# A change to a kernel

A Trainium2 kernel in raw Bass. Each change is traced through the code before it is run; then its result is given, and at the end why.

## The inputs

The reference program's inputs, by name, type and shape:

~~~text
x: float32 [4, 512, 256]
cond_256: float32 [4, 64]
L0_cond_Wqkv: float32 [768, 256]
L0_cond_bqkv: float32 [768]
L0_cond_Wout: float32 [256, 256]
L0_cond_bout: float32 [256]
L0_cond_Wc1: float32 [256, 320]
L0_cond_bc1: float32 [256]
L0_cond_Wc2: float32 [16, 256]
L0_cond_bc2: float32 [16]
L0_cond_We1: float32 [256, 64]
L0_cond_be1: float32 [256]
L0_cond_We2: float32 [256, 256]
L0_cond_be2: float32 [256]
L0_cond_ln_g: float32 [256]
L0_cond_ln_b: float32 [256]
L1_cond_q_right: float32 [4, 64]
L1_cond_spectral_gate: float32 [1, 1, 1, 64]
~~~

## The kernel

This version passes the check below. Parts that the changes do not touch are left out, as marked.

~~~python
from contextlib import ExitStack
import concourse.bass as bass
from concourse import mybir
ALU = mybir.AluOpType
ACT = mybir.ActivationFunctionType
AX_X = mybir.AxisListType.X
F32 = mybir.dt.float32
F32R = mybir.dt.float32r
P = 128
B, S, E = 4, 512, 256
H, HD, CD = 16, 16, 64
KT = E // P
IT = S // P
HG = 4
G = H // HG
GF = HG * HD
VW = 32
# ... lines 18 to 22 left out
MAX_ROW = TERMS * HD
HALF = P // 2
PAIRS = H // 2
K_LO, Q_LO = 0, 2
PER = G * IT * 2
# ... lines 28 to 31 left out
def pair_of(s):
    b, r = divmod(s, PER)
    return b, r // GS, s % IT, r % GS // IT
def step_of(b, g, j, pp):
# ... lines 36 to 43 stand in the diff
TWICE = tuple(s for s, n in enumerate(FIRST_TILES) if n == 2)
def smax_at(s):
    if s < len(FIRST_TILES):
        u = AHEAD + sum(FIRST_TILES[:s])
        return range(u, u + FIRST_TILES[s])
    return range(s + LEAD, min(s + LEAD + 1, STEPS))
# ... lines 50 to 95 stand in the diff
        k = job_bank(job)
# ... lines 97 to 109 stand in the diff
W64_E1, W64_C1, W64_COND, W64_QR, W64_GATE, W64_QUAT, W64_SIGN, W64_END = 0, 256, 512, 516, 520, 521, 553, 585
# ... lines 111 to 113 left out
         [(-1, 2), (1, 3), (1, 0), (-1, 1)], [(-1, 3), (-1, 2), (1, 1), (1, 0)]]
# ... lines 115 to 129 stand in the diff
        wc2 = sb("wc2", [P, KT, VW])
        c64 = sb("c64", [CD, W64_END])
        row = sb("row", [P, ROW_END])
        frow = sb("frow", [B, FROW_END])
        col = sb("col", [P, COL_END])
        pe_tab = sb("pe_tab", [P, S])
# ... lines 136 to 143 stand in the diff
        stack = sb("stack", [P, 2, PAIRS, S], F32R)
        vals = sb("vals", [P, IT, H, VW])
        hT = sb("hT", [P, KT, S])
        zs = sb("zs", [P, P])
        ez = sb("ez", [P, IT, H])
        coh = sb("coh", [P, IT, H])
# ... lines 150 to 175 left out
        fexp = sb("fexp", [B, S])
        fpair = sb("fpair", [B, P])
# ... lines 178 to 184 stand in the diff
        def rows_of(b, n):
# ... lines 186 to 190 left out
        st_all = ctx.enter_context(nc.psum_tensor("st_ps", [P, 2, S], F32))
        o_ps = ctx.enter_context(nc.psum_tensor("o_ps", [P, S], F32))
        job_ps = [ctx.enter_context(nc.psum_tensor(f"job_ps{i}", [P, S], F32)) for i in range(2)] + [o_ps]
# ... lines 194 to 202 left out
        ld_col, ld_wqk, ld_wvc, ld_w64, ld_row = map(
            sem, ("ld_col", "ld_wqk", "ld_wvc", "ld_w64", "ld_row"))
        ld_frow = sem("ld_frow")
        ld_we2, ld_wc2, ld_ident, ld_pe, ld_wo = map(sem, ("ld_we2", "ld_wc2", "ld_ident", "ld_pe", "ld_wo"))
        ld_ones, ld_dbias = sem("ld_ones"), sem("ld_dbias")
        ld_wdir = [sem(f"ld_wdir{pp}") for pp in range(2)]
        ld_x, ld_tok = sem("ld_x"), sem("ld_tok")
# ... lines 210 to 215 stand in the diff
            sem, ("qk_f_done", "qk_hi_done", "qk_lo_done", "qk_written"))
        stack_loaded = [sem(f"stack_loaded{g}") for g in range(G)]
        ones_filled, warm_set = sem("ones_filled"), sem("warm_set")
        smax_filled, smax_reduced = sem("smax_filled"), sem("smax_reduced")
        max_rows_done, max_loaded = sem("max_rows_done"), sem("max_loaded")
        st_filled, exp_done, av_done, o_raw_done = map(sem, ("st_filled", "exp_done", "av_done", "o_raw_done"))
        v_new_done, v_ready, v_blank = sem("v_new_done"), sem("v_ready"), sem("v_blank")
        v_pairs_done, v_sum_done = sem("v_pairs_done"), sem("v_sum_done")
        h_ready, zs_done, ez_done, coh_done = map(sem, ("h_ready", "zs_done", "ez_done", "coh_done"))
        last_out_filled = sem("last_out_filled")
        norm_step, fvec_done, oT_ready = sem("norm_step"), sem("fvec_done"), sem("oT_ready")
        y_done, out_ready = sem("y_done"), sem("out_ready")
        out_stored = [sem(f"out_stored{n}") for n in range(2)]
        pool_step = sem("pool_step")
        map_spread, amap_done, wf_done = sem("map_spread"), sem("amap_done"), sem("wf_done")
        hE_done, fld_done, fpair_done, frecip_done = map(sem, ("hE_done", "fld_done", "fpair_done", "frecip_done"))
        fdev_done, fsq_done = sem("fdev_done"), sem("fsq_done")
        fpairT_done, fmax_done, fexp_done, fatt_done = map(
            sem, ("fpairT_done", "fmax_done", "fexp_done", "fatt_done"))
        fa_written, fa_loaded = sem("fa_written"), sem("fa_loaded")
        QK = ("q0", "k0", "q1", "k1")
        def read_out(job, b):
            n = int(job[-1]) if job[-1].isdigit() else 0
            if job in QK:
                return qk_f_done, 4 * b + QK.index(job) + 1
            for beside, r in with_maxima(b).items():
                if job == f"max{r}":
                    return {"z": zs_done, "zT": ez_done, "field": fvec_done}[beside], b + 1
            return {
                "v": (v_new_done, 2 * b + n + 1), "max": (max_rows_done, BP * b + n + 1),
                "coh": (h_ready, KT * b + n + 1), "z": (zs_done, b + 1),
                "tokens": (norm_step, 3 * (G * b + n) + 3), "back": (oT_ready, KT * b + n + 1),
                "out": (out_ready, IT * b + n + 1), "cond": (hE_done, 4), "field_pre": (fld_done, 1),
                "amap": (amap_done, n + 1), "field_pair": (fpairT_done, 1), "field_logits": (fexp_done, 1),
            }[job.rstrip("01234567")]
        def job_due(job, b, s):
            return JOB_AT.get((job, b)) == s
        def filled(eng, job, b):
            eng.wait_ge(job_filled[JOB_BANK[job, b]], filled_before((job, b)) + 1)
            return job_ps[JOB_BANK[job, b]]
        block = ctx.enter_context(nc.Block())
# ... lines 257 to 263 stand in the diff
            sp.wait_ge(ld_x_first[0], 16)
# ... lines 265 to 281 stand in the diff
            def write_hi(b, n, side):
                if b:
                    for g in (2 * n, 2 * n + 1):
                        wait(sp, stack_loaded[g], 32 * (b if g else b - 1))
# ... lines 286 to 294 left out
            def read_stack(b, g):
                wait(sp, st_filled, 2 * (PER * (b - 1) + GS * (g + 1)) if b else 0)
                sp.wait_ge(qk_written, 64 * (2 * b + g // 2 + 1))
                for a in range(2):
                    first = g % 2 * HG + 2 * a
                    src = scratch[g // 2].rearrange("a t (r h) s -> (t r) a h s", h=P // HD)
                    sp.dma_start(stack[a * HALF:a * HALF + MAX_ROW, :, 2 * g:2 * g + 2, :].bitcast(F32),
                                 src[:, :, first:first + 2, :]).then_inc(stack_loaded[g], 16)
            def load_maxima(p):
                sp.wait_ge(max_rows_done, p + 1)
                wait(sp, st_filled, 2 * IT * (p - BP + 1))
                for a in range(2):
                    at = a * HALF + MAX_ROW
                    sp.dma_start(stack[at:at + 1, 0, p % BP, :].bitcast(F32).rearrange("o (i p) -> o i p", p=P),
                                 max_rows[a * IT:(a + 1) * IT, :].bitcast(F32)).then_inc(max_loaded, 16)
            def load_field(b):
                wait(sp, oT_ready, KT * b)
                sp.dma_start(fa_now[:, :], fa_rows[b:b + 1].to_broadcast([P, S])).then_inc(fa_loaded, 16)
            def store(b, half):
                sp.wait_ge(out_ready, IT * b + 2 * half + 2)
# ... lines 315 to 320 stand in the diff
            load_maxima(0)
            sp.wait_ge(ld_ones, 16)
            for a in range(2):
                at = a * HALF + MAX_ROW
                sp.dma_start(stack[at:at + 1, 1, GP:PAIRS].bitcast(F32),
                             ones_copy.rearrange("o (n s) -> o n s", s=S)).then_inc(ones_filled, 16)
# ... lines 327 to 330 left out
            load_x(1)
            sp.dma_start(wc2[:, :, :], wc2T.rearrange("(k p) n -> p k n", p=P)).then_inc(ld_wc2, 16)
            load_maxima(1)
            read_stack(0, 2)
# ... lines 335 to 347 stand in the diff
            write_lo(1, 0, 1)
# ... lines 349 to 355 left out
            write_lo(1, 1, 1)
            load_maxima(7)
            read_stack(1, 2)
# ... lines 359 to 364 stand in the diff
                more = b < B - 1
                load_maxima(BP * b + 1)
                read_stack(b, 3)
# ... lines 368 to 373 stand in the diff
                    write_hi(b + 1, 0, 1)
# ... lines 375 to 386 stand in the diff
                    write_hi(b + 1, 1, 1)
                    write_lo(b + 1, 1, 1)
                load_maxima(BP * b + 5)
                if more:
# ... lines 391 to 393 left out
                if more:
                    read_stack(b + 1, 2)
                store(b - 1, 0)
                if not more:
# ... lines 398 to 403 stand in the diff
                sp.wait_ge(out_stored[n], 16 * B)
        @block.gpsimd
        def _(pool):
            count = [0]
            def chain(ins):
                ins.then_inc(pool_step, 1)
                count[0] += 1
# ... lines 411 to 421 stand in the diff
                pool.wait_ge(qk_f_done, 4 * b + 2 * n + side + 1)
# ... lines 423 to 432 left out
            def sum_values(b):
                pool.wait_ge(v_new_done, 2 * (b + 1))
                wait(pool, fvec_done, b)
                nc.gpsimd.tensor_tensor(v_sum[:, :, :], v_new[:, 0:2], v_new[:, 2:4], ALU.add).then_inc(v_pairs_done, 1)
                pool.wait_ge(v_pairs_done, b + 1)
                nc.gpsimd.tensor_tensor(v_sum[:, 0], v_sum[:, 0], v_sum[:, 1], ALU.add).then_inc(v_sum_done, 1)
            def values(b, g):
                pool.wait_ge(v_new_done, 2 * (b + 1))
                wait(pool, av_done, IT * (G * (b - 1) + g + 1) if b else 0)
                src = v_new[:, :, g * GF:(g + 1) * GF].rearrange("p i (h d) -> p i h d", h=HG)
                part = vals[:, :, g * HG:(g + 1) * HG]
                nc.gpsimd.tensor_tensor(part[:, :, :, 0:HD], src, part[:, :, :, HD:HD + 1]
                                        .to_broadcast([P, IT, HG, HD]), ALU.mult).then_inc(v_ready, 1)
# ... lines 446 to 457 left out
            def y_product(b, k):
                if k == 0:
                    wait(pool, out_stored[b % 2], 32 * (b // 2))
                dst, a, s = y_parts(y[:, b % 2], tmp, x_tok[:, :, :], IT)[k]
                chain(nc.gpsimd.tensor_tensor(dst, a, s, ALU.mult))
            def y_sum(b, k):
                ins = nc.gpsimd.tensor_tensor(y[:, b % 2], y[:, b % 2], tmp, ALU.add)
                if k == 3:
                    ins.then_inc(y_done, 1)
                    pool.wait_ge(y_done, b + 1)
                else:
                    chain(ins)
            nc.gpsimd.memset(vals[:, :, :, :], 0.0).then_inc(v_blank, 1)
            chain(nc.gpsimd.memset(n_half[:, :], -0.5))
# ... lines 472 to 481 stand in the diff
            q_T = c64[:, W64_COND:W64_GATE].rearrange("d (n c) -> d n c", n=2)
# ... lines 483 to 544 left out
            pool.wait_ge(ld_row, 16)
            for b in range(B):
                more = b + 1 < B
                if b and more:
# ... lines 549 to 591 stand in the diff
            def qk_first(n, side):
                ps = filled(act, QK[2 * n + side], 0)
                m = COL_BQK + 2 * side + n
                nc.scalar.activation(rows_of(0, n)[1][:, side, :], ps[:, :], ACT.Identity,
                                     bias=col[:, m:m + 1]).then_inc(qk_hi_done, 1)
                qk_plain(0, n, side)
            def qk_plain(b, n, side):
                ps = filled(act, QK[2 * n + side], b)[:, :]
                if b:
                    act.wait_ge(qk_lo_done, 4 * b + 2 * n + side - 1)
                m = COL_BQK + 2 * side + n
                nc.scalar.activation(rows_of(b, n)[0][:, side, :], ps, ACT.Identity,
                                     bias=col[:, m:m + 1]).then_inc(qk_f_done, 1)
            def max_row(b, r):
# ... lines 606 to 611 left out
                wait(act, max_loaded, 32 * p)
                nc.scalar.activation(max_rows[:, :], ps[0:2 * IT, 0:P], ACT.Copy, scale=-1.0).then_inc(max_rows_done, 1)
# ... lines 614 to 654 left out
            def exponentials(s):
                act.wait_ge(st_filled, 2 * (s + 1))
                if s >= RING:
                    b, g, j, _ = pair_of(s - RING)
                    act.wait_ge(av_done, IT * (G * b + g) + j + 1)
# ... lines 660 to 669 left out
            def read_jobs(s):
                for b in range(B):
# ... lines 672 to 676 left out
                    if job_due("field_pair", b, s):
                        field_turned()
                    if job_due("field_logits", b, s):
# ... lines 680 to 707 stand in the diff
            direct_high(1, 1)
            qk_first(1, 0)
            qk_first(1, 1)
# ... lines 711 to 724 left out
        def _(dve):
# ... lines 726 to 731 left out
            def values(b, half):
                ps = filled(dve, f"v{half}", b)
                if half == 0:
                    wait(dve, v_ready, G * b)
                    wait(dve, v_sum_done, b)
                if b == 0:
                    dve.wait_ge(ld_row, 16)
                nc.vector.tensor_tensor(
                    v_new[:, 2 * half:2 * half + 2, :], ps[:, :].rearrange("p (i e) -> p i e", i=2),
                    row[:, ROW_BV:ROW_BV + E].unsqueeze(1).to_broadcast([P, 2, E]), ALU.add).then_inc(v_new_done, 1)
# ... lines 742 to 776 left out
            def reduce_scores(u):
                b, g, pp, i = smax_of(u)
                for a in range(2):
                    v = 2 * u + a
                    at = a * IT + i
# ... lines 782 to 792 left out
            def read_jobs(s):
                for b in range(B):
# ... lines 795 to 806 left out
                    for i in range(IT):
                        if job_due(f"out{i}", b, s):
                            output(b, i)
                    for half in range(2):
                        if job_due(f"v{half}", b, s):
# ... lines 812 to 818 stand in the diff
            direct_low(0, 1)
# ... lines 820 to 838 left out
        def _(pe):
            def claim(job, b):
                if JOB_BEFORE[job, b] is None:
                    wait(pe, dir_lo_done, 3 if JOB_BANK[job, b] == 2 else 0)
# ... lines 843 to 879 stand in the diff
                    pe.wait_ge(warm_set, 1)
                c0 = (2 * pp + side) * P
                nc.tensor.matmul(direct_bank(pp, side), dbias[:, c0:c0 + P], warm[:, :], start=True, stop=False)
            def direct(pp, side, k):
# ... lines 884 to 887 left out
                c0 = (2 * pp + side) * P
                ins = nc.tensor.matmul(direct_bank(pp, side), w_dir[:, k, c0:c0 + P], x_raw[:, k, :], start=False,
                                       stop=(k == KT - 1))
                if k == KT - 1:
                    ins.then_inc(dir_filled, 1)
            def coherence_rows(b, ps):
                pe.wait_ge(h_ready, KT * (b + 1))
                if b == 0:
                    pe.wait_ge(ld_wc2, 16)
                for k in range(KT):
                    for i in range(IT):
                        ins = nc.tensor.matmul(ps[i * VW:(i + 1) * VW, :], wc2[:, k, :], hT[:, k, i * P:(i + 1) * P],
# ... lines 900 to 904 left out
            def field_out(b, ps):
                pe.wait_ge(v_sum_done, b + 1)
                for blk in range(KT):
                    ins = nc.tensor.matmul(ps[:, blk:blk + 1], v_sum[:, 0, blk * P:(blk + 1) * P],
                                           vals[:, 0, 0, HD:HD + 1], start=True, stop=True)
                return ins
            def maxima_rows(b, r):
                p = BP * b + r
                if p == 0:
                    pe.wait_ge(dir_lo_done, 2)
                    pe.wait_ge(ld_ident, 16)
                    ps, done = st_all[:, 1], maxA_filled
                else:
                    ps, done = claim(f"max{r}", b)
                pe.wait_ge(smax_reduced, 2 * IT * (p + 1))
                ins = nc.tensor.transpose(ps[0:2 * IT, 0:P], maxima[:, p % 4, :], ident[:, :])
# ... lines 921 to 980 left out
            def field_turned():
                ps, done = claim("field_pair", 0)
                pe.wait_ge(fpair_done, 1)
                nc.tensor.transpose(ps[:, 0:B], fpair[:, :], ident[0:B, 0:B]).then_inc(done, 1)
            def field_logits():
                ps, done = claim("field_logits", 0)
# ... lines 987 to 989 left out
            def scores_for_max(u):
                b, g, pp, i = smax_of(u)
                if b == 0 and g == 0:
                    pe.wait_ge(dir_lo_done, 2 * (pp + 1))
                elif u % GS == 0:
                    pe.wait_ge(stack_loaded[g], 32 * (b + 1 if g else b))
                wait(pe, smax_reduced, 2 * u + 2 - SMAX)
                for a in range(2):
                    at = a * HALF
                    nc.tensor.matmul(smax_all[:, (2 * u + a) % SMAX], stack[at:at + MAX_ROW, 0, 2 * g + pp, i * P:(i + 1) * P],
                                     stack[at:at + MAX_ROW, 1, 2 * g + pp, :],
                                     start=True, stop=True).then_inc(smax_filled, 1)
            def scores(s):
# ... lines 1003 to 1007 left out
                wait(pe, exp_done, st_before(s) + 1)
# ... lines 1009 to 1013 left out
                for a in range(2):
                    at = a * HALF
# ... lines 1016 to 1018 left out
            def weigh_values(n):
                b, g, j = n // (G * IT), n // IT % G, n % IT
                pe.wait_ge(exp_done, step_of(b, g, j, 1) + 1)
                if j == 0:
                    if n == 0:
                        pe.wait_ge(v_blank, 2)
                        pe.wait_ge(*read_out("v1", 0))
                    pe.wait_ge(v_ready, G * b + g + 1)
                    wait(pe, norm_step, 3 * (G * b + g))
                for h in range(HG):
                    a, pp = divmod(h, 2)
                    ins = nc.tensor.matmul(o_ps[h * VW:(h + 1) * VW, :], vals[:, j, HG * g + h, :],
# ... lines 1031 to 1040 stand in the diff
                        if job_due(f"max{r}", b, s):
                            maxima_rows(b, r)
                for b in range(B):
                    for g in range(G):
                        if job_due(f"tokens{g}", b, s):
                            by_tokens(b, g)
                    for blk in range(KT):
                        if job_due(f"back{blk}", b, s):
                            by_features(b, blk)
                if job_due("z", 0, s):
# ... lines 1051 to 1058 stand in the diff
                for n in range(2):
                    if job_due(f"amap{n}", 0, s):
                        map_rows(n)
                if job_due("field_pair", 0, s):
                    field_turned()
                if job_due("field_logits", 0, s):
                    field_logits()
                for b in range(B):
# ... lines 1067 to 1089 stand in the diff
            pe.wait_ge(dir_lo_done, 1)
            direct_bias_rows(1, 1)
# ... lines 1092 to 1111 stand in the diff
                jobs(s)
                if s in LAST_OUT_STEPS:
                    last_output(LAST_OUT_STEPS[s], 0)
            weigh_values(B * G * IT - 1)
# ... lines 1116 to 1119 left out
def kernel(x, cond_256, L0_cond_Wqkv, L0_cond_bqkv, L0_cond_Wout, L0_cond_bout, L0_cond_Wc1, L0_cond_bc1,
# ... lines 1121 to 1137 left out
    w64 = np.concatenate([f(L0_cond_We1).T, f(L0_cond_Wc1)[:, E:].T, q_left.T, q_right.T,
                          f(L1_cond_spectral_gate).reshape(CD, 1), parts.reshape(CD, 32), signs.reshape(CD, 32)],
# ... lines 1140 to 1145 stand in the diff
        for half in range(2):
            for t in range(TERMS):
                for pp in range(2):
                    placed[pp, :, half, t * HD:(t + 1) * HD] = a[:, 2 * half + pp]
        return placed.reshape(2 * E, -1)
    direct_bias = direct(bqkv).reshape(2, 2, 2, HALF)
# ... lines 1152 to 1155 left out
    rows = np.concatenate([bqkv[2 * E:], f(L0_cond_bout)])[None, :]
    frows = np.concatenate([f(L0_cond_be2), f(L0_cond_ln_g), f(L0_cond_ln_b)])[None, :]
    bc2, wc2 = zeros(IT, VW), zeros(VW, E)
    bc2[:, :H], wc2[:H] = f(L0_cond_bc2), f(L0_cond_Wc2)
# ... lines 1160 to 1167 stand in the diff
    }
    arrays = {name: np.ascontiguousarray(a) for name, a in arrays.items()}
# ... lines 1170 to 1174 left out
~~~

## The check

Each version is built for the chip and then run in the instruction-level simulator with its race detector on. The run must end, and the outputs must be finite and agree with the reference within bounds. A version can fail by a data race, a semaphore race, a deadlock, NaN or inf, wrong values, a read of memory that it has not written, or a refusal by the build. The simulator fills memory that was never written with NaN and refuses most reads of bytes that still belong to an earlier tile.

## Change 1, to the kernel above

~~~diff
--- before.py
+++ after.py
@@ -36,8 +36,8 @@
     return PER * b + GS * g + IT * pp + j
 def av_step(n):
     return GS * (n // IT) + IT + 1 + n % IT
-AHEAD = 6
-FIRST_TILES = (2, 0, 1, 1, 2, 1, 1, 2, 1, 2)
+AHEAD = 4
+FIRST_TILES = (2, 2, 1, 1, 2, 1, 1, 2, 1, 2)
 LEAD = AHEAD + sum(FIRST_TILES) - len(FIRST_TILES)
 GP = 2
 BP = G * GP
@@ -50,46 +50,56 @@
 def smax_of(u):
     b, r = divmod(u, PER)
     return b, r // GS, r % GS // IT, r % IT
-JOB_STEP = {"q0": 1 - PER, "k0": 4 - PER, "q1": 9 - PER, "k1": 12 - PER, "v0": 17 - PER, "v1": 20 - PER,
-            "coh0": 25 - PER, "coh1": 28 - PER, **{f"max{r}": IT * r - 5 for r in range(BP)},
-            "tokens0": 11, "tokens1": 19, "tokens2": 27, "tokens3": PER + 3, "back0": 27, "back1": PER + 11,
-            "out0": PER + 18, "out1": PER + 26, "out2": PER + 34, "out3": PER + 42}
-JOB_STEP_OF = {0: {"q0": -4, "k0": -3, "q1": -2, "k1": -1, "cond": -1, "v0": 0, "max1": 1, "v1": 1, "coh0": 2,
-                   "coh1": 3, "max2": 5, "z": 5, "amap0": 6, "max3": 8, "amap1": 10, "field_pre": 13,
-                   "field_pair": 21, "field_logits": 24, "back0": 35},
-               1: {"q0": 9 - PER, "k0": 12 - PER, "q1": 17 - PER, "k1": 18 - PER, "v0": 20 - PER, "coh0": 25 - PER,
-                   "v1": 26 - PER, "coh1": 28 - PER},
-               B - 2: {"back1": PER + 9, "out0": PER + 12, "out1": PER + 17, "out2": PER + 18, "out3": PER + 20},
-               B - 1: {"back0": 22}}
-FIRST = ("v0", "v1", "coh0", "coh1")
-RANK = ["cond", *(f"max{r}" for r in range(BP)), "tokens0", "tokens1", "tokens2", "tokens3", "back0", "back1", "z",
-        "field_pre", "amap0", "amap1", "field_pair", "field_logits", "out0", "out1", "out2", "out3",
-        "q0", "k0", "q1", "k1", "v0", "v1", "coh0", "coh1"]
-BANK_OF = {("cond", 0): 2, ("k0", 0): 1, ("k1", 0): 1, ("v1", 0): 2, ("coh1", 0): 1,
-           ("z", 0): 1, ("field_pre", 0): 1, ("max3", 0): 0, ("amap1", 0): 1, ("field_pair", 0): 1, ("field_logits", 0): 1,
-           ("k1", 1): 1, ("v1", 1): 1, ("back1", B - 1): 0}
+SLOTS = 4
+FIRST_PRODUCTS = ([(0, c, s) for k in (0, 2) for c in (0, 1) for s in (k, k + 1)] + [(1, 0, s) for s in range(SLOTS)])
+PRODUCTS = ([(0, 0, s) for s in range(SLOTS)] + [(1, 0, s) for s in range(SLOTS)] + [(0, 1, s) for s in range(SLOTS)])
+PAIR_OF = {"qk0": ("q0", "k0"), "qk1": ("q1", "k1"), "coh": ("coh0", "coh1")}
+PAIR_STEP = {"qk0": 1 - PER, "qk1": 9 - PER, "coh": 25 - PER}
+PAIR_PARTS = (2, 5, 5)
+PAIR_STEP_OF = {0: {"qk0": -4, "qk1": -2, "coh": 2}, 1: {"qk0": 10 - PER, "qk1": 17 - PER, "coh": 25 - PER}}
+VALUE_STEPS = (17 - PER, 18 - PER, 19 - PER, 20 - PER)
+VALUE_STEPS_OF = {0: (0, 0, 1, 1), 1: (20 - PER, 22 - PER, 28 - PER, 29 - PER)}
+JOB_STEP = {**{f"max{r}": IT * r - 5 for r in range(BP)},
+            "tokens0": 9, "tokens1": 17, "tokens2": 25, "tokens3": PER + 1, "back0": 22, "back1": PER + 6,
+            "out0": PER + 12, "out1": PER + 20, "out2": PER + 28, "out3": PER + 36}
+JOB_STEP_OF = {0: {"cond": -1, "max1": 2, "max2": 5, "z": 5, "amap0": 6, "max3": 8, "amap1": 8, "field_pre": 15,
+                   "field_pair": 22, "field_logits": 24, "back0": PER + 5},
+               B - 2: {"back1": PER + 6, "out0": PER + 10, "out1": PER + 12, "out2": PER + 18, "out3": PER + 20}}
+RANK = ["q0", "k0", "q1", "k1", "coh0", "coh1", "cond", *(f"max{r}" for r in range(BP)),
+        "tokens0", "tokens1", "tokens2", "tokens3", "back0", "back1", "z",
+        "field_pre", "amap0", "amap1", "field_pair", "field_logits", "out0", "out1", "out2", "out3", "v0", "v1"]
+BANK_OF = {("v1", 0): 2, ("max2", 0): 0, ("max3", 0): 0, ("z", 0): 1, ("amap0", 0): 0, ("amap1", 0): 1}
 def with_maxima(b):
-    return {"zT": 3, "field": 6} if b == 0 else {"z": 2, "zT": 3, "field": 6}
+    return {"zT": 3, "field": 6} if b == 0 else {"z": 1, "zT": 2, "field": 6}
+def pair_parts(pair, b):
+    first = PER * b + PAIR_STEP_OF.get(b, PAIR_STEP)[pair]
+    sizes = (6, 6) if (pair, b) == ("coh", 0) else PAIR_PARTS
+    return {first + i: range(sum(sizes[:i]), sum(sizes[:i + 1])) for i in range(len(sizes))}
+def value_steps(b):
+    return [PER * b + t for t in VALUE_STEPS_OF.get(b, VALUE_STEPS)]
 def job_steps():
-    when = {}
+    when, first = {}, {}
     for b in range(B):
         for name, t in {**JOB_STEP, **JOB_STEP_OF.get(b, {})}.items():
             if not (b == 0 and name == "max0") and not (b == B - 1 and name.startswith("out")):
-                when[name, b] = PER * b + t
-    return when
-JOB_AT = job_steps()
+                when[name, b] = first[name, b] = PER * b + t
+        for pair, names in PAIR_OF.items():
+            steps = pair_parts(pair, b)
+            for name in names:
+                first[name, b], when[name, b] = min(steps), max(steps)
+        for half in range(2):
+            first[f"v{half}", b], when[f"v{half}", b] = value_steps(b)[2 * half:2 * half + 2]
+    return when, first
+JOB_AT, JOB_FROM = job_steps()
 def job_rank(job):
-    at = JOB_AT[job]
-    return at, at in TWICE and job[0] not in FIRST, RANK.index(job[0])
+    return JOB_FROM[job], job not in (("v0", 0), ("v1", 0)), RANK.index(job[0])
 JOB_ORDER = sorted(JOB_AT, key=job_rank)
 LAST_OUT = STEPS - GS + 1
 LAST_OUT_STEPS = {LAST_OUT + i: i for i in range(IT)}
 WIDE = STEPS - LEAD + 2
 def job_bank(job):
-    name = job[0].rstrip("01234567")
-    if name == "max":
-        return BANK_OF.get(job, int(job[0][-1]) % 2)
-    return BANK_OF.get(job, {"tokens": 2, "back": 1, "out": 1}.get(name, 0))
+    name, n = job[0].rstrip("01234567"), int(job[0][-1]) if job[0][-1].isdigit() else 0
+    return BANK_OF.get(job, {"k": 1, "coh": n, "v": n, "max": (2, 1)[n % 2], "tokens": 2, "out": 2, "cond": 2}.get(name, 0))
 def job_banks():
     bank, before, last = {}, {}, {0: None, 1: None, 2: None}
     for job in JOB_ORDER:
@@ -97,13 +107,14 @@
         bank[job], before[job], last[k] = k, last[k], job
     return bank, before, last[1]
 JOB_BANK, JOB_BEFORE, LAST_IN_1 = job_banks()
-X_HIGH = {3: [(1, 0)], 4: [(1, 1)], **{PER * (b - 2) + 14 + 4 * k: [(b, k)] for b in range(2, B) for k in range(KT)}}
+X_HIGH = {5: [(1, 0)], 6: [(1, 1)], **{PER * (b - 1) - 3 + k: [(b, k)] for b in range(2, B) for k in range(KT)}}
 def filled_before(job):
     return sum(JOB_BANK[other] == JOB_BANK[job] for other in JOB_ORDER[:JOB_ORDER.index(job)])
 def st_pair(s):
     return 1 if s >= WIDE and (s - WIDE) % 2 else 0
 def st_before(s):
     return s - 2 if s >= WIDE + 1 else s - 1
+W_QK, W_COH, W_V, W_END = 0, 1024, 1536, 2048
 ROW_BV, ROW_BOUT, ROW_END = 0, 256, 512
 FROW_BE2, FROW_LNG, FROW_LNB, FROW_END = 0, 256, 512, 768
 COL_BQK, COL_BC1, COL_BE1, COL_LOW, COL_BC2, COL_END = 0, 4, 6, 8, 10, 11
@@ -115,15 +126,15 @@
 def wait(eng, sem, value):
     if value > 0:
         eng.wait_ge(sem, value)
-def build(nc, x, xT, wqkvT, wc1T, wdirT, wc2T, we2T, woutT, w64, rows, frows, cols, pe_table, identity, ones, direct_bias, out):
+def build(nc, x, xT, w_all, wdirT, wc2T, we2T, woutT, w64, rows, frows, cols, pe_table, identity, ones, direct_bias, out):
     with ExitStack() as ctx:
         def sb(name, shape, dt=F32):
             return ctx.enter_context(nc.sbuf_tensor(name, shape, dt))
         def sem(name):
             return ctx.enter_context(nc.semaphore(name))
-        w_raw = sb("w_raw", [P, KT, 1024])
-        w_hi = sb("w_hi", [P, KT, 1024], F32R)
-        w_lo = sb("w_lo", [P, KT, 1024], F32R)
+        w_raw = sb("w_raw", [P, W_END])
+        w_hi = sb("w_hi", [P, W_END], F32R)
+        w_lo = sb("w_lo", [P, W_END], F32R)
         we2 = sb("we2", [P, KT, E])
         wo = sb("wo", [P, KT, E])
         wf = sb("wf", [P, KT, E])
@@ -136,8 +147,8 @@
         ident = sb("ident", [P, P])
         x_tok = sb("x_tok", [P, IT, E])
         x_raw = sb("x_raw", [P, KT, S])
-        x_hi = sb("x_hi", [P, 2, KT, S], F32R)
-        x_lo = sb("x_lo", [P, 2, KT, S], F32R)
+        x_hi = sb("x_hi", [P, SLOTS, S], F32R)
+        x_lo = sb("x_lo", [P, SLOTS, S], F32R)
         qk_f = sb("qk_f", [P, 2, S])
         qk_hi = sb("qk_hi", [P, 2, S], F32R)
         qk_lo = sb("qk_lo", [P, 2, S], F32R)
@@ -178,7 +189,7 @@
         fpairT = sb("fpairT", [P, B])
         fvec = sb("fvec", [P, KT])
         fa_now = pe_tab
-        oT = w_raw[:, :, :].rearrange("p k n -> p (k n)").rearrange("p (b k s) -> p b k s", b=2, k=KT)
+        oT = w_raw[:, :].rearrange("p (b k s) -> p b k s", b=2, k=KT)
         second_f, second_hi, second_lo = (t.rearrange("p i e -> p (i e)").rearrange("p (a s) -> p a s", a=2)
                                           for t in (o_tok[:, :, :], x_tok[:, :, :], y[:, 1]))
         second_hi, second_lo = second_hi.bitcast(F32R), second_lo.bitcast(F32R)
@@ -210,6 +221,7 @@
         ld_x_first = [sem(f"ld_x_first{k}") for k in range(KT)]
         maxA_filled = sem("maxA_filled")
         w_hi_done, w_lo_done, x_hi_done, x_lo_done = map(sem, ("w_hi_done", "w_lo_done", "x_hi_done", "x_lo_done"))
+        x_hi_turned, x_lo_turned = sem("x_hi_turned"), sem("x_lo_turned")
         dir_filled, dir_hi_done, dir_lo_done = map(sem, ("dir_filled", "dir_hi_done", "dir_lo_done"))
         job_filled = [sem(f"job_filled{i}") for i in range(3)]
         qk_f_done, qk_hi_done, qk_lo_done, qk_written = map(
@@ -257,7 +269,6 @@
         @block.sync
         def _(sp):
             wdir = wdirT.rearrange("(k p) n -> p k n", p=P)
-            qk_w = wqkvT.rearrange("(k p) n -> p k n", p=P)
             sp.dma_start(dbias[:, :], direct_bias).then_inc(ld_dbias, 16)
             sp.dma_start(w_dir[:, :, 0:E], wdir[:, :, 0:E]).then_inc(ld_wdir[0], 16)
             sp.dma_start(col[:, :], cols).then_inc(ld_col, 16)
@@ -265,17 +276,22 @@
             sp.dma_start(w_dir[:, :, E:2 * E], wdir[:, :, E:2 * E]).then_inc(ld_wdir[1], 16)
             sp.dma_start(ones_copy, ones).then_inc(ld_ones, 16)
             sp.dma_start(ident[:, :], identity).then_inc(ld_ident, 16)
-            sp.dma_start(w_raw[:, :, 2 * E:3 * E], qk_w[:, :, 2 * E:3 * E]).then_inc(ld_wvc, 16)
-            sp.dma_start(w_raw[:, :, 3 * E:4 * E],
-                         wc1T[0:E, :].rearrange("(k p) n -> p k n", p=P)).then_inc(ld_wvc, 16)
-            sp.dma_start(c64[:, :], w64).then_inc(ld_w64, 16)
-            sp.dma_start(row[:, :], rows.to_broadcast([P, ROW_END])).then_inc(ld_row, 16)
+            sp.dma_start(w_raw[:, W_COH:W_END], w_all[:, W_COH:W_END]).then_inc(ld_wvc, 16)
             def load_x(b):
                 wait(sp, x_lo_done, b)
                 if b == 1:
                     sp.wait_ge(dir_filled, 4)
                 sp.dma_start(x_raw[:, :, :],
                              xT.rearrange("(k p) (b s) -> b p k s", p=P, b=B)[b]).then_inc(ld_x, 16)
+            def turn_x(done, value, part, turned):
+                sp.wait_ge(done, value)
+                for a in range(2):
+                    sp.dma_start(part[a * HALF:(a + 1) * HALF, KT:SLOTS].bitcast(F32),
+                                 part[(1 - a) * HALF:(2 - a) * HALF, 0:KT].bitcast(F32)).then_inc(turned, 16)
+            def turn_x_hi(b):
+                turn_x(x_hi_done, 2 * b + 2, x_hi, x_hi_turned)
+            def turn_x_lo(b):
+                turn_x(x_lo_done, b + 1, x_lo, x_lo_turned)
             def load_tokens(b):
                 wait(sp, y_done, b)
                 sp.dma_start(x_tok[:, :, :], x.rearrange("b (i p) e -> b p i e", p=P)[b]).then_inc(ld_tok, 16)
@@ -315,6 +331,10 @@
                 dst = out.rearrange("b (i p) e -> b p i e", p=P)[b]
                 sp.dma_start(dst[:, 2 * half:2 * half + 2, :],
                              y[:, b % 2, 2 * half:2 * half + 2, :]).then_inc(out_stored[b % 2], 16)
+            turn_x_hi(0)
+            turn_x_lo(0)
+            sp.dma_start(c64[:, :], w64).then_inc(ld_w64, 16)
+            sp.dma_start(row[:, :], rows.to_broadcast([P, ROW_END])).then_inc(ld_row, 16)
             for side in range(2):
                 write_hi(0, 0, side)
                 write_lo(0, 0, side)
@@ -335,13 +355,15 @@
             sp.dma_start(we2[:, :, :], we2T.rearrange("(k p) n -> p k n", p=P)).then_inc(ld_we2, 16)
             sp.dma_start(frow[:, :], frows.to_broadcast([B, FROW_END])).then_inc(ld_frow, 16)
             load_maxima(2)
+            turn_x_hi(1)
+            turn_x_lo(1)
             read_stack(0, 3)
+            load_x(2)
             sp.dma_start(wo[:, :, :], woutT.rearrange("(k p) n -> p k n", p=P)).then_inc(ld_wo, 16)
             sp.dma_start(pe_tab[:, :], pe_table).then_inc(ld_pe, 16)
             load_maxima(3)
             load_tokens(0)
             load_maxima(4)
-            load_x(2)
             write_hi(1, 0, 0)
             write_lo(1, 0, 0)
             write_hi(1, 0, 1)
@@ -359,6 +381,8 @@
             load_maxima(8)
             sp.wait_ge(fatt_done, 1)
             sp.dma_start(fa_rows, fexp[:, :]).then_inc(fa_written, 16)
+            turn_x_hi(2)
+            turn_x_lo(2)
             sp.wait_ge(fa_written, 16)
             load_field(0)
             for b in range(1, B):
@@ -368,6 +392,8 @@
                 if b + 2 < B:
                     load_x(b + 2)
                 load_maxima(BP * b + 2)
+                if b >= 2:
+                    store(b - 2, 1)
                 if more:
                     write_hi(b + 1, 0, 0)
                     write_lo(b + 1, 0, 0)
@@ -375,12 +401,10 @@
                     write_lo(b + 1, 0, 1)
                 load_maxima(BP * b + 3)
                 load_tokens(b)
+                load_field(b)
                 if more:
                     read_stack(b + 1, 0)
-                load_field(b)
                 load_maxima(BP * b + 4)
-                if b >= 2:
-                    store(b - 2, 1)
                 if more:
                     write_hi(b + 1, 1, 0)
                     write_lo(b + 1, 1, 0)
@@ -398,6 +422,9 @@
                     store(b - 1, 1)
                 else:
                     load_maxima(BP * b + 8)
+                if b + 2 < B:
+                    turn_x_hi(b + 2)
+                    turn_x_lo(b + 2)
             for half in range(2):
                 store(B - 1, half)
             for n in range(2):
@@ -411,11 +438,11 @@
                 pool.wait_ge(pool_step, count[0])
             def w_low(n, c0, c1):
                 pool.wait_ge(w_hi_done, n + 1)
-                nc.gpsimd.tensor_tensor(w_lo[:, :, c0:c1], w_raw[:, :, c0:c1], w_hi[:, :, c0:c1].bitcast(F32),
+                nc.gpsimd.tensor_tensor(w_lo[:, c0:c1], w_raw[:, c0:c1], w_hi[:, c0:c1].bitcast(F32),
                                         ALU.subtract).then_inc(w_lo_done, 1)
             def x_low(b):
                 pool.wait_ge(x_hi_done, 2 * b + 2)
-                nc.gpsimd.tensor_tensor(x_lo[:, b % 2], x_raw[:, :, :], x_hi[:, b % 2].bitcast(F32),
+                nc.gpsimd.tensor_tensor(x_lo[:, 0:KT], x_raw[:, :, :], x_hi[:, 0:KT].bitcast(F32),
                                         ALU.subtract).then_inc(x_lo_done, 1)
             def qk_high(b, n, side):
                 qk_f_of, qk_hi_of, _ = rows_of(b, n)
@@ -472,10 +499,10 @@
             chain(nc.gpsimd.memset(n_ones[:, :], 1.0))
             pool.wait_ge(v_blank, 1)
             nc.gpsimd.memset(vals[:, :, :, HD:HD + 1], 1.0).then_inc(v_blank, 1)
-            w_low(0, 0, 2 * E)
+            w_low(0, W_QK, W_COH)
             qk_low(0, 0, 0)
             qk_low(0, 0, 1)
-            w_low(1, 2 * E, 4 * E)
+            w_low(1, W_COH, W_END)
             qk_low(0, 1, 0)
             qk_low(0, 1, 1)
             pool.wait_ge(ld_w64, 16)
@@ -549,43 +576,47 @@
                     qk_split(b + 1, 0, 0)
                     qk_split(b + 1, 0, 1)
                 y_bias(b)
+                y_product(b, 0)
                 if b and more:
                     qk_split(b + 1, 1, 0)
                     qk_split(b + 1, 1, 1)
-                y_product(b, 0)
                 y_product(b, 1)
                 if b == 0:
                     pool.wait_ge(frecip_done, 1)
                     nc.gpsimd.tensor_scalar(fexp[:, :], fexp[:, :], fstat[:, 7:8], FI, ALU.mult,
                                             ALU.mult).then_inc(fatt_done, 1)
                 y_sum(b, 1)
-                if b + 2 < B:
-                    x_low(b + 2)
-                y_product(b, 2)
-                y_sum(b, 2)
+                if b:
+                    y_product(b, 2)
+                    y_sum(b, 2)
                 if more:
                     values(b + 1, 0)
                     values(b + 1, 1)
+                    sum_values(b + 1)
+                    values(b + 1, 2)
+                if b + 2 < B:
+                    x_low(b + 2)
+                if not b:
+                    y_product(b, 2)
+                    y_sum(b, 2)
                 y_product(b, 3)
                 y_sum(b, 3)
                 if more:
-                    values(b + 1, 2)
-                    sum_values(b + 1)
                     values(b + 1, 3)
         @block.scalar
         def _(act):
             def x_high(b):
                 for k in range(KT):
                     act.wait_ge(ld_x_first[k], 16)
-                nc.scalar.activation(x_hi[:, b % 2], x_raw[:, :, :], ACT.Copy).then_inc(x_hi_done, 2)
+                nc.scalar.activation(x_hi[:, 0:KT], x_raw[:, :, :], ACT.Copy).then_inc(x_hi_done, 2)
             def x_high_half(b, k):
                 act.wait_ge(ld_x, 16 * b)
-                wait(act, h_ready, KT * (b - 1))
-                wait(act, v_new_done, 2 * (b - 1))
-                nc.scalar.activation(x_hi[:, b % 2, k], x_raw[:, k], ACT.Copy).then_inc(x_hi_done, 1)
+                act.wait_ge(h_ready, KT * b)
+                act.wait_ge(v_new_done, 2 * b)
+                nc.scalar.activation(x_hi[:, k], x_raw[:, k], ACT.Copy).then_inc(x_hi_done, 1)
             def w_high(loaded, value, c0, c1):
                 act.wait_ge(loaded, value)
-                nc.scalar.activation(w_hi[:, :, c0:c1], w_raw[:, :, c0:c1], ACT.Copy).then_inc(w_hi_done, 1)
+                nc.scalar.activation(w_hi[:, c0:c1], w_raw[:, c0:c1], ACT.Copy).then_inc(w_hi_done, 1)
             def direct_high(pp, side):
                 act.wait_ge(dir_filled, 2 * pp + side + 1)
                 nc.scalar.activation(stack[:, side, pp, :], direct_bank(pp, side), ACT.Copy).then_inc(dir_hi_done, 1)
@@ -680,28 +711,24 @@
                         field_exp()
                     for n in range(2):
                         for side in range(2):
-                            if job_due(QK[2 * n + side], b, s):
-                                if b:
-                                    qk_plain(b, n, side)
-                                else:
-                                    qk_first(n, side)
+                            if b and job_due(QK[2 * n + side], b, s - side):
+                                qk_plain(b, n, side)
                     for blk in range(KT):
-                        if job_due(f"coh{blk}", b, s):
+                        if job_due(f"coh{blk}", b, s - blk):
                             coherence_hidden(b, blk)
             for k in range(KT):
                 act.dma_start(x_raw[:, k, :], xT.rearrange("(k p) (b s) -> b k p s", p=P, b=B)[0, k]
                               ).then_inc(ld_x_first[k], 16)
-            act.dma_start(w_raw[:, :, 0:2 * E], wqkvT.rearrange("(k p) n -> p k n", p=P)[:, :, 0:2 * E]
-                          ).then_inc(ld_wqk, 16)
+            act.dma_start(w_raw[:, W_QK:W_COH], w_all[:, W_QK:W_COH]).then_inc(ld_wqk, 16)
             act.wait_ge(warm_set, 1)
             nc.scalar.activation(zs[0:1, 0:1], warm[:, 0:1], ACT.Exp)
             x_high(0)
             direct_high(0, 0)
-            w_high(ld_wqk, 16, 0, 2 * E)
+            w_high(ld_wqk, 16, W_QK, W_COH)
             act.wait_ge(ld_col, 16)
             direct_high(0, 1)
             qk_first(0, 0)
-            w_high(ld_wvc, 32, 2 * E, 4 * E)
+            w_high(ld_wvc, 16, W_COH, W_END)
             qk_first(0, 1)
             direct_high(1, 0)
             max_row(0, 0)
@@ -812,7 +839,7 @@
                             values(b, half)
             nc.vector.memset(warm[:, :], 1.0).then_inc(warm_set, 1)
             dve.wait_ge(x_hi_done, 2)
-            nc.vector.tensor_tensor(x_lo[:, 0], x_raw[:, :, :], x_hi[:, 0].bitcast(F32),
+            nc.vector.tensor_tensor(x_lo[:, 0:KT], x_raw[:, :, :], x_hi[:, 0:KT].bitcast(F32),
                                     ALU.subtract).then_inc(x_lo_done, 1)
             dve.wait_ge(ld_col, 16)
             direct_low(0, 0)
@@ -843,37 +870,46 @@
                 else:
                     pe.wait_ge(*read_out(*JOB_BEFORE[job, b]))
                 return job_ps[JOB_BANK[job, b]], job_filled[JOB_BANK[job, b]]
-            def split_product(out_ap, stat, mov, part):
-                for n in part:
-                    k, a, c = ((0, 0, 0), (1, 0, 0), (0, 0, 1), (1, 0, 1), (0, 1, 0), (1, 1, 0))[n]
-                    ins = nc.tensor.matmul(out_ap, stat(a, k), mov(c, k), start=(n == 0), stop=(n == 3 * KT - 1))
-                return ins
             w = (w_hi, w_lo)
             xs = (x_hi, x_lo)
-            def project(job, b, part=range(3 * KT)):
+            def project_pair(pair, b, part):
+                c0, width = {"qk0": (W_QK, 2 * P), "qk1": (W_QK + P, 2 * P), "coh": (W_COH, P)}[pair]
+                names = PAIR_OF[pair]
                 if part[0] == 0:
-                    claim(job, b)
-                k = JOB_BANK[job, b]
-                ps, done = job_ps[k], job_filled[k]
-                kind, n = job[:-1], int(job[-1])
-                pe.wait_ge(x_hi_done, 2 * b + 2)
-                pe.wait_ge(x_lo_done, b + 1)
-                if b == 0:
-                    pe.wait_ge(w_hi_done, 1 if kind in "qk" else 2)
-                    if part[-1] >= 2 * KT:
-                        pe.wait_ge(w_lo_done, 1 if kind in "qk" else 2)
-                if kind == "v":
-                    for tile in range(2):
-                        i = 2 * n + tile
-                        ins = split_product(ps[:, tile * E:(tile + 1) * E],
-                                            lambda a, k: xs[a][:, b % 2, k, i * P:(i + 1) * P],
-                                            lambda c, k: w[c][:, k, 2 * E:3 * E], part)
-                else:
-                    c0 = {"q": 0, "k": E, "coh": 3 * E}[kind] + n * P
-                    ins = split_product(ps[:, :], lambda a, k: w[a][:, k, c0:c0 + P],
-                                        lambda c, k: xs[c][:, b % 2, k, :], part)
-                if part[-1] == 3 * KT - 1:
-                    ins.then_inc(done, 1)
+                    claim(names[0], b)
+                    claim(names[1], b)
+                for m in part:
+                    a, c, s = (PRODUCTS if b else FIRST_PRODUCTS)[m]
+                    if pair == "qk0":
+                        if c:
+                            pe.wait_ge(x_lo_turned if s >= KT else x_lo_done, 32 * (b + 1) if s >= KT else b + 1)
+                        else:
+                            pe.wait_ge(x_hi_turned if s >= KT else x_hi_done, 32 * (b + 1) if s >= KT else 2 * b + 2)
+                    if b == 0 and m == part[0]:
+                        pe.wait_ge(w_hi_done, 2 if pair == "coh" else 1)
+                    if b == 0 and a:
+                        pe.wait_ge(w_lo_done, 2 if pair == "coh" else 1)
+                    at = c0 + s * width
+                    for half, name in enumerate(names):
+                        rows_at = half * HALF
+                        ins = nc.tensor.matmul(job_ps[half][:, :], w[a][rows_at:rows_at + HALF, at:at + P],
+                                               xs[c][rows_at:rows_at + HALF, s, :], start=(m == 0),
+                                               stop=(m == len(PRODUCTS) - 1))
+                        if m == len(PRODUCTS) - 1:
+                            ins.then_inc(job_filled[half], 1)
+            def project_values(b, i):
+                half, tile = divmod(i, 2)
+                if tile == 0:
+                    claim(f"v{half}", b)
+                    if b == 0:
+                        pe.wait_ge(w_lo_done, 2)
+                ps = job_ps[JOB_BANK[f"v{half}", b]]
+                for n, (a, c, k) in enumerate([(0, 0, 0), (0, 0, 1), (0, 1, 0), (0, 1, 1), (1, 0, 0), (1, 0, 1)]):
+                    at = W_V + k * E
+                    ins = nc.tensor.matmul(ps[:, tile * E:(tile + 1) * E], xs[c][:, k, i * P:(i + 1) * P],
+                                           w[a][:, at:at + E], start=(n == 0), stop=(n == 3 * KT - 1))
+                if tile == 1:
+                    ins.then_inc(job_filled[JOB_BANK[f"v{half}", b]], 1)
             def direct_bias_rows(pp, side):
                 if pp == side == 0:
                     pe.wait_ge(ld_dbias, 16)
@@ -1031,10 +1067,17 @@
                                            probs[:, step_of(b, g, j, pp) % RING, a, :], start=(j == 0),
                                            stop=(j == IT - 1))
                 ins.then_inc(av_done, 1)
-            def first_jobs(s):
-                for job in ("v0", "v1", "coh0", "coh1"):
-                    if job_due(job, 0, s):
-                        project(job, 0)
+            def pair_jobs(s):
+                for b in range(B):
+                    for pair in PAIR_OF:
+                        part = pair_parts(pair, b).get(s)
+                        if part and s >= 0:
+                            project_pair(pair, b, part)
+            def value_jobs(s, first):
+                for b in range(1) if first else range(1, B):
+                    for i in range(IT):
+                        if value_steps(b)[i] == s:
+                            project_values(b, i)
             def small_jobs(s):
                 for b in range(B):
                     for r in range(BP):
@@ -1051,8 +1094,6 @@
                     ps, done = claim("z", 0)
                     coherence_rows(0, ps[:, 0:P]).then_inc(done, 1)
             def jobs(s):
-                if s not in TWICE:
-                    first_jobs(s)
                 small_jobs(s)
                 if job_due("field_pre", 0, s):
                     field_rows()
@@ -1067,23 +1108,20 @@
                     for i in range(IT):
                         if job_due(f"out{i}", b, s):
                             output(b, i)
-                for b in range(1, B):
-                    for job in QK + ("v0", "v1", "coh0", "coh1"):
-                        if job_due(job, b, s):
-                            project(job, b)
+                value_jobs(s, False)
             direct_bias_rows(0, 0)
             direct_bias_rows(0, 1)
             direct(0, 0, 0)
             direct(0, 0, 1)
             direct(0, 1, 0)
             direct(0, 1, 1)
-            project("q0", 0, range(2 * KT))
+            project_pair("qk0", 0, range(0, 4))
             direct_bias_rows(1, 0)
             scores_for_max(0)
             direct(1, 0, 0)
-            project("q0", 0, range(2 * KT, 3 * KT))
+            project_pair("qk0", 0, range(4, 8))
             scores_for_max(1)
-            project("k0", 0)
+            project_pair("qk0", 0, range(8, 12))
             scores_for_max(2)
             direct(1, 0, 1)
             scores_for_max(3)
@@ -1092,20 +1130,17 @@
             direct(1, 1, 0)
             maxima_rows(0, 0)
             direct(1, 1, 1)
+            project_pair("qk1", 0, range(12))
             conditions()
-            project("q1", 0)
-            scores_for_max(4)
-            project("k1", 0)
-            scores_for_max(5)
             for s in range(STEPS):
                 scores(s)
-                if s in TWICE:
-                    scores_for_max(smax_at(s)[0])
-                    first_jobs(s)
-                    scores_for_max(smax_at(s)[1])
-                else:
-                    for u in smax_at(s):
-                        scores_for_max(u)
+                tiles = smax_at(s)
+                for u in tiles[:1]:
+                    scores_for_max(u)
+                pair_jobs(s)
+                value_jobs(s, True)
+                for u in tiles[1:]:
+                    scores_for_max(u)
                 for n in range(B * G * IT):
                     if av_step(n) == s:
                         weigh_values(n)
@@ -1140,6 +1175,12 @@
                          axis=1)
     by_part = lambda a: a.reshape(4, P // HD, HD, -1).transpose(0, 2, 1, 3).reshape(2 * E, -1)
     wqkv, bqkv = f(L0_cond_Wqkv), f(L0_cond_bqkv)
+    def paired(first, second):
+        place = lambda a, order: a.reshape(-1, SLOTS, HALF)[:, order].transpose(2, 1, 0).reshape(HALF, -1)
+        return np.concatenate([place(first, [0, 2, 1, 3]), place(second, [1, 3, 0, 2])])
+    wqk, wc1 = by_part(wqkv[:2 * E]), f(L0_cond_Wc1)[:, :E]
+    w_all = np.concatenate([paired(wqk[:E], wqk[E:]), paired(wc1[:P], wc1[P:]),
+                            wqkv[2 * E:].T.reshape(KT, P, E).transpose(1, 0, 2).reshape(P, -1)], axis=1)
     def direct(a):
         a = a[:2 * E].reshape(2, H, HD, -1)
         placed = zeros(2, 2, 2, HALF, a.shape[-1])
@@ -1160,8 +1201,7 @@
     cols = np.concatenate([by_part(bqkv[:2 * E]).reshape(4, P), f(L0_cond_bc1).reshape(2, P),
                            f(L0_cond_be1).reshape(2, P), low, bc2.reshape(1, P)]).T
     arrays = {
-        "x": f(x), "xT": f(x).reshape(B * S, E).T,
-        "wqkvT": np.concatenate([by_part(wqkv[:2 * E]), wqkv[2 * E:]]).T, "wc1T": f(L0_cond_Wc1).T,
+        "x": f(x), "xT": f(x).reshape(B * S, E).T, "w_all": w_all,
         "wdirT": direct(wqkv).T, "wc2T": wc2.T, "we2T": f(L0_cond_We2).T, "woutT": f(L0_cond_Wout).T, "w64": w64,
         "rows": rows, "frows": frows, "cols": cols, "pe_table": table, "identity": np.eye(P, dtype=np.float32),
         "ones": np.ones((1, (PAIRS - GP) * S), np.float32), "direct_bias": direct_bias.reshape(1, 2 * E),
~~~

### Trace

1. Hunks in order.
- Constants: AHEAD 6 to 4, FIRST_TILES[1] 0 to 2.
- Job tables: `PAIR_OF`, `PAIR_STEP_OF`, `VALUE_STEPS_OF`, `JOB_STEP_OF`, `RANK`, `BANK_OF`, `job_rank`, `job_bank`. They fix the three job banks, `JOB_BEFORE`, and the counts on `job_filled`.
- `X_HIGH` steps move; `W_QK..W_END` are new.
- `w_raw`, `w_hi` and `w_lo` become flat [P, 2048]. `x_hi` and `x_lo` become [P, 4, S], single buffered.
- The `oT` view changes; semaphores `x_hi_turned` and `x_lo_turned` are new.
- SP: `turn_x` copies swapped halves into slots 2 and 3; loads of c64, row, x and y stores are moved.
- Pool: `x_low`, `w_low`, and the order of `values`, `sum_values` and `y_product`.
- Act: x_high, w_high, and read-out steps shifted by `s - side` and `s - blk`.
- PE: `project_pair` with 64-row operands, `project_values`, new prologue order, `pair_jobs` and `value_jobs`.
- Host: `paired` and `w_all`.

2. Score lead. Old: 6 + 13 - 10 = 9. New: 4 + 15 - 10 = 9. The prologue issues u = 0..3, matching AHEAD = 4. Step 0 takes u = 4, 5, step 1 takes 6, 7, step 2 takes 8. FIRST_TILES hands over at step 10 with u = 19 = 10 + 9. The sequence is contiguous.

3. Weight shapes. `paired` reshapes 256 outputs by 256 inputs to (256, 4, 64), reorders and transposes to (64, 4, 256), giving 1024 columns. For wc1 halves it gives 64 by 4·128 = 512 columns, and values give 2·256 = 512. Total 2048 = `W_END`. Slot s of the first half uses input blocks 0, 2, 1, 3. x slots 0 and 1 on partitions 0-63 hold blocks 0 and 2, and the turned slots hold 1 and 3. The lower half holds 1, 3, then 0, 2, matching `[1, 3, 0, 2]`. The values agree.

4. Can x_hi, now single buffered, be overwritten early? `x_high_half(b, k)` has `act.wait_ge(h_ready, KT * b)` and `act.wait_ge(v_new_done, 2 * b)`. For b = 1 that is 2 and 2, so both hidden rows and both value halves of batch 0 were read out. PE matmuls complete in program order according to the Trainium skill's TensorE page, so earlier q/k products are also finished. `x_low` waits on x_hi_done 2b + 2, which carries the same guarantee. The turn DMAs start after that, and PE waits for 32(b + 1), both DMAs' full counts. No overwrite appears.

5. Two 64-row matmuls, with partitions 0-63 and 64-127, may overlap. Do they write one bank? `job_ps[half]` gives bank 0 for the first name and bank 1 for the second, so the row tiles have different banks. The PSUM page's warning about row tiles in one bank is met.

6. Do the prologue claims work? At b = 0, q0 and k0 have starting key -4 and q1 and k1 have -2. k0 is first in bank 1, so `JOB_BEFORE` is None and the bank needs no wait. q1 and k1 wait for `qk_f_done` 1 and 2, which act raises in `qk_first(0, 0)` and `qk_first(0, 1)`; neither depends on later PE work. cond has key -1 in bank 2 and waits `dir_lo_done` 3. This part advances.

7. Steps 0 and 1. (v0, 0): tiles at 0, 0 in bank 0, after q1: waits qk_f_done 3. (v1, 0): tiles at 1, 1 in bank 2, after cond: waits hE_done 4. Both jobs open and close inside one step.

8. Step 2 for batch 0. `PAIR_STEP_OF[0]["coh"]` is 2 and the sizes are (6, 6), so `pair_parts` gives {2: range(0, 6), 3: range(6, 12)}. In `job_steps`, first = 2 and when = 3 for coh0 and coh1. The coh1 accumulation therefore stays open in bank 1 from step 2 to step 3. Does any other job claim bank 1 between?

9. Candidates for bank 1. `JOB_STEP_OF[0]` has `"max1": 2`. `BANK_OF` lists max2 and max3 of batch 0 but not max1, so `"max": (2, 1)[n % 2]` with n = 1 gives bank 1. `job_rank` of coh1 is (2, True, 5), since q0, k0, q1, k1, coh0, coh1 lead `RANK`. max1 has (2, True, 8), after cond and max0. coh1 precedes max1, and z follows in bank 1 at 5. So `JOB_BEFORE["max1", 0]` is ("coh1", 0).

10. The PE stream at s = 2. `pair_jobs(2)` claims coh0 and coh1, then issues m = 0..5 on both. The `.then_inc(job_filled[half], 1)` is given only when `m == len(PRODUCTS) - 1`, which is 11, so nothing is raised. Then `jobs(2)` calls `small_jobs(2)`. `job_due("max1", 0, 2)` holds, so `maxima_rows(0, 1)` takes its `else` branch, `ps, done = claim(f"max{r}", b)`, because p = 1. The claim executes `pe.wait_ge(*read_out(*JOB_BEFORE[job, b]))`.

11. What value is awaited? `read_out("coh1", 0)` is `(h_ready, KT * b + n + 1)`, hence h_ready ≥ 2. Can something else have raised it? Act calls `coherence_hidden(0, 0)` at s = 3 and `coherence_hidden(0, 1)` at s = 4. The body is left out, but the bank's contents are complete only with m = 11. The helper `filled` waits for `job_filled[1]` to reach `filled_before(coh1) + 1`, which is k0, k1, coh1 = 3. Only two increments on bank 1 exist before PE reaches step 3. PE sits in step 2, and m = 6..11 are behind it on the same in-order engine.

12. Could the claim have a hidden escape? The numbering of the `claim` lines leaves no room for another branch between the None case and the `else`. Could the tie go the other way, max1 before coh1? Rank index 8 against 5 excludes it, and the v0/v1 flag is True for both. The cycle is PE waits h_ready 2, act waits job_filled 3, PE must issue step 3. It does not depend on timing.

13. Remaining places briefly. Steady bank 1 intervals are k0 1-3, k1 9-11, v1 19-20, coh1 25-27, with odd maxima at 7, 15, 23, 31: no overlap. For b = 1 they are 10-12, 17-19, 25-27 and 28-29, also clear of those steps. In bank 0, back0 of general b at 22 is clear of v0 17-18 and coh0 25-27, and back1 at 6 lies between the qk intervals. Only batch 0's split coherence pair is crossed. Where `x_low(1)` stands in the Pool stream is left out, and it matters only after step 2.

14. Forecast. The layouts, turned copies and x reuse hold in the printed lines. The first fault to be met is the claim of max1 in bank 1 while coh1 is half issued there. PE should stop for ever at step 2 on every schedule, before any output is stored, and no race or wrong value is expected earlier.

Verdict before the run: it deadlocks (chance of passing: 3 in 100).

### Result

The version failed with a data race.

~~~text
PsumBankConflict: PSUM bank conflict (core 0): PE WRITE(job_ps0) and the earlier Activation READ(job_ps0) both use PSUM bank 6, partitions 0-31, and nothing orders them: the earlier instruction is Activation instruction #18 and engine PE is only synchronized with Activation instructions through #16.
Prior Instruction I-755 : ACT Activation wait:S[job_filled0]>=2 out=[dt.float32@o_tok_set:[[1024, 128], [1, 512]]] in=[dt.float32@job_ps0_set:[[512, 128], [1, 512]], dt.float32@col_set+1:[[11, 128], [1, 1]], 1, 0] func=ActivationFunctionType.Identity  update:S[qk_f_done]++1
Current Instruction I-2251 :  PE Matmult wait:S[w_hi_done]>=1 out=[dt.float32@job_ps0_set:[[512, 128], [1, 512]]] in=[dt.float32r@x_lo_set+1536:[[2048, 64], [1, 512]], dt.float32r@w_hi_set+896:[[2048, 64], [1, 128]]] start_tensor_calc=False stop_tensor_calc=False tile_size=(64, 128) tile_position=(0, 0) 
~~~

## Trying a fix

The earlier access, wait `job_filled0` 2 and bias column 1, is Act's read of q1. The PE write uses x_lo slot 3 (offset 1536) and w_hi column 128 + 3·256 = 896: qk1, m = 7. Its `w_hi_done` wait means `part[0]` is 7. `PAIR_PARTS` (2, 5, 5) from -2 gives steps -2, -1 and 0, so `pair_jobs(0)` repeats m = 7..11 after the prologue issued all twelve. A start at -3 ends at -1.

Other schedule slips: step 12's max1 claim needs bank 2; batch 1's v0 tiles at 20 and 22 enclose `field_pair`, whose claim in bank 0 precedes tile 22; outputs now use bank 2, yet `weigh_values` shows no wait for their DVE reads. Each is mended where it arises, keeping the paired products.

~~~diff
--- before.py
+++ after.py
@@ -57,7 +57,7 @@
 PAIR_STEP = {"qk0": 1 - PER, "qk1": 9 - PER, "coh": 25 - PER}
 PAIR_PARTS = (2, 5, 5)
-PAIR_STEP_OF = {0: {"qk0": -4, "qk1": -2, "coh": 2}, 1: {"qk0": 10 - PER, "qk1": 17 - PER, "coh": 25 - PER}}
+PAIR_STEP_OF = {0: {"qk0": -4, "qk1": -3, "coh": 2}, 1: {"qk0": 10 - PER, "qk1": 17 - PER, "coh": 25 - PER}}
 VALUE_STEPS = (17 - PER, 18 - PER, 19 - PER, 20 - PER)
-VALUE_STEPS_OF = {0: (0, 0, 1, 1), 1: (20 - PER, 22 - PER, 28 - PER, 29 - PER)}
+VALUE_STEPS_OF = {0: (0, 0, 1, 1), 1: (20 - PER, 21 - PER, 28 - PER, 29 - PER)}
 JOB_STEP = {**{f"max{r}": IT * r - 5 for r in range(BP)},
             "tokens0": 9, "tokens1": 17, "tokens2": 25, "tokens3": PER + 1, "back0": 22, "back1": PER + 6,
@@ -69,5 +69,5 @@
         "tokens0", "tokens1", "tokens2", "tokens3", "back0", "back1", "z",
         "field_pre", "amap0", "amap1", "field_pair", "field_logits", "out0", "out1", "out2", "out3", "v0", "v1"]
-BANK_OF = {("v1", 0): 2, ("max2", 0): 0, ("max3", 0): 0, ("z", 0): 1, ("amap0", 0): 0, ("amap1", 0): 1}
+BANK_OF = {("v1", 0): 2, ("max1", 0): 2, ("max2", 0): 0, ("max3", 0): 0, ("z", 0): 1, ("amap0", 0): 0, ("amap1", 0): 1}
 def with_maxima(b):
     return {"zT": 3, "field": 6} if b == 0 else {"z": 1, "zT": 2, "field": 6}
@@ -1062,4 +1062,7 @@
                     pe.wait_ge(v_ready, G * b + g + 1)
                     wait(pe, norm_step, 3 * (G * b + g))
+                    outs = [job for job in JOB_ORDER if job[0].startswith("out") and JOB_AT[job] < av_step(n)]
+                    if outs:
+                        pe.wait_ge(*read_out(*outs[-1]))
                 for h in range(HG):
                     a, pp = divmod(h, 2)
~~~

qk1 now ends before step 0, so nothing repeats. max1 waits for v1's read, and the first weighted sum waits for exp_done 5, which likely follows Act's max1 read. v0 closes before field_pair claims bank 0. Each output is read before the next weighted sum enters its bank. The new output waits could close a cycle through left-out code, and the early Pool order stays unseen; another schedule fault may remain. Chance of passing: 58 in 100.

The patched version deadlocked.

~~~text
DeadlockException: Deadlock detected!
simulate(): machine quiescent with 37 timeline(s) still parked — deadlock:
  core 0 I-1595: parked on SemWait { wait: SyncWait { sync_type: semaphore, id: 142, ant_name: Some("smax_filled"), wait_mode: sem_ge_imm, wait_value: Some(78), wait_reg: None }, receive_overhead_ns: 7 }
  core 0 I-1597: parked on DeviceAcquire { device: Engine { engine: DVE, component: WAIT_STAGE }, role: OTHER, parts: DeviceParts { mask: 65535, mode: 0 } }
  core 0 I-1599: parked on DeviceAcquire { device: Engine { engine: DVE, component: WAIT_STAGE }, role: OTHER, parts: DeviceParts { mask: 65535, mode: 0 } }
  core 0 I-1601: parked on DeviceAcquire { device: Engine { engine: DVE, component: WAIT_STAGE }, role: OTHER, parts: DeviceParts { mask: 65535, mode: 0 } }
[cut]
~~~

### A second try, on top of the first

The repeated qk1 part no longer shows, and the run got past the batch 0 schedule; a later cycle now appears. DVE waits for `smax_filled` 78 = 2·38 + 2, tile u = 38, which PE issues at step 29 = 38 - 9. PE therefore stops between tile 37 at step 28 and tile 38. The list is cut before any PE or Act entry, so the exact pair is only likely. What is special there is batch 1's v1: tile 2 at step 28 makes PE claim bank 1 on `h_ready` 4, and tile 3 at step 29 holds back `v_new_done` 4, for which Act's `x_high_half(2, 0)` waits at step 29. From batch 2 on, v1 precedes coh. Bank 1 is free between k1, read at step 20, and max7 at step 23, so v1 belongs at step 22.

~~~diff
--- before.py
+++ after.py
@@ -59,5 +59,5 @@
 PAIR_STEP_OF = {0: {"qk0": -4, "qk1": -3, "coh": 2}, 1: {"qk0": 10 - PER, "qk1": 17 - PER, "coh": 25 - PER}}
 VALUE_STEPS = (17 - PER, 18 - PER, 19 - PER, 20 - PER)
-VALUE_STEPS_OF = {0: (0, 0, 1, 1), 1: (20 - PER, 21 - PER, 28 - PER, 29 - PER)}
+VALUE_STEPS_OF = {0: (0, 0, 1, 1), 1: (20 - PER, 21 - PER, 22 - PER, 22 - PER)}
 JOB_STEP = {**{f"max{r}": IT * r - 5 for r in range(BP)},
             "tokens0": 9, "tokens1": 17, "tokens2": 25, "tokens3": PER + 1, "back0": 22, "back1": PER + 6,
~~~

Batch 1's v1 opens and closes in step 22; max7 then waits for `v_new_done` 4 and coh1 follows max7. PE has no v1 claim at step 28, and the value half of Act's wait at step 29 is met early, as in later batches. DVE's half 0 already guards reuse of `v_new`. The cut message leaves the stopped Act or PE wait unproved; a left-out wait could keep the deadlock, and later batches have not yet run. Chance of passing: 36 in 100.

The patched version passed the check.

The run confirms that the first patch plus v1 at step 22 passes; the patched version was not run on a chip. The repeat is cured. Which wait closed the second cycle, and whether the `out_ready` waits are needed, stays unproven: both rest on left-out lines. Batch 1 gives up its late v1. "the run got past the batch 0 schedule" is false: batch 0's tokens3 (33) and back0 (37) come after step 29.

## Why change 1 failed

A part that a prologue issues by hand must not also fall on a step that the loop issues; a table entry for a step below 0 does no harm, because `pair_jobs` is called only from step 0 on. Before the change the loop's `first_jobs` named only v0, v1, coh0 and coh1 for batch 0, and its other projections began at batch 1. A resumed part runs no `claim`, so nothing orders it after the reader.

By the Trainium skill's PSUM page, TensorE writing while ScalarE reads one bank and quadrant raises `PSUM_COLLISION` and can spoil the read. The repeated m = 11 also increments both `job_filled` counters again, so later waits can pass early (not run).

A rule for such schedules: a claim may wait only for reads that need nothing behind it on its own engine. Moving batch 1's v1 alone ended the deadlock of the first patched version, so its place took part in it; which engine closed the cycle was not shown.

The trace in hindsight. Step 8 ran `pair_parts` for `coh` only; no step ran it for batch 0's `qk1`. Step 6 took the prologue call as the only issue, and step 7 listed step 0 without `pair_jobs(0)`.

Step 11's "Only two increments on bank 1 exist" is false: k0, k1 and the repeated m = 11 give three, which meets the wait for 3. Step 12's link "act waits job_filled 3" falls with it, and step 14's forecast of no earlier race is false. The cycle over max1 is still likely, since PE stuck in step 2 never issues `scores(3)` and ACT's `exponentials(3)` needs it. It was not run; the patched version puts max1 in bank 2 and lacks this crossing.

Step 13's "Only batch 0's split coherence pair is crossed" is also wrong. Batch 1's v0 is open in bank 0 from step 20 to 22, and `field_pair` claims that bank at 22, before `value_jobs(s, False)` closes it. With the repeat removed, that is a second likely deadlock (not run), removed in the patched version by closing v0 at 21. The step also called batch 1's intervals clear, up to v1 at 28-29, but an interval check sees only bank overlap. With the other repairs in place the run deadlocked near there, and moving v1 alone made it pass.

To carry over. When a schedule table feeds a loop and a prologue issues some of the same work by hand, expand every table entry for the first batch and confirm that no part already issued by hand falls on step 0 or later. Count the increments from any repeat before relying on a semaphore total. Clear bank intervals alone do not exclude a cycle of waits.
